# A change to a kernel

A Trainium2 kernel in raw Bass for eight cores. Each change is traced through the code before it is run; then its result is given, and at the end why.

## The inputs

From the reference program:

~~~python
kernel_name = 'mk_seq_preln_d1_jaxref_1024_4da2b6'
~~~

The reference program's inputs, by name, type and shape, before any split over the cores:

~~~text
L0_attn_hidden_states: float32 [8, 2048, 1024]
L0_attn_Wq: float32 [1024, 1024]
L0_attn_bq: float32 [1024]
L0_attn_Wk: float32 [1024, 1024]
L0_attn_bk: float32 [1024]
L0_attn_Wv: float32 [1024, 1024]
L0_attn_bv: float32 [1024]
L0_attn_Wo: float32 [1024, 1024]
L0_attn_bo: float32 [1024]
L0_ffn_wqkv: float32 [2, 1024, 1536]
L0_ffn_q_scale: float32 [2, 64]
L0_ffn_k_scale: float32 [2, 64]
L0_ffn_wo: float32 [2, 512, 1024]
L0_ffn_ln_g: float32 [2, 1024]
L0_ffn_ln_b: float32 [2, 1024]
L0_ffn_w1: float32 [2, 1024, 5460]
L0_ffn_b1: float32 [2, 5460]
L0_ffn_w2: float32 [2, 2730, 1024]
L0_ffn_b2: float32 [2, 1024]
~~~

## The kernel

This version passes the check below. Parts that the changes do not touch are left out, as marked.

~~~python
import contextlib
import numpy as np
import ml_dtypes
import concourse.bass as bass
import concourse.mybir as mybir
from concourse.bass_utils import run_bass_kernel_spmd
F32 = mybir.dt.float32
BF16 = mybir.dt.bfloat16
AF = mybir.ActivationFunctionType
ALU = mybir.AluOpType
AX = mybir.AxisListType
BF = ml_dtypes.bfloat16
N = 2048
DM = 1024
NT = 16
DC = 8
HID = 2730
NU = 22
# ... lines 19 to 42 left out
def _inner_xpos_tables():
# ... lines 44 to 50 left out
    scale = base[None, :] ** power[:, None]
    scale = np.concatenate([scale, scale], -1)
    return (np.cos(freqs) * scale, np.sin(freqs) * scale,
            np.cos(freqs) / scale, np.sin(freqs) / scale)
# ... lines 55 to 134 left out
    def up(self, *key, by=1):
        self.count += by
        self.table[key] = self.count
        return self.handle, by
    def at(self, *key):
        return self.handle, self.table[key] if self.known else 1
# ... lines 141 to 151 left out
def build_program(values, known):
# ... lines 153 to 170 left out
    dw = {nm: nc.dram_tensor(nm, list(sh), F32, kind="ExternalInput").ap()
# ... lines 172 to 177 left out
    def sem(name):
        return Sem(stack.enter_context(nc.semaphore(name)), values.setdefault(name, {}), known)
    def ring(name, n):
        return [sem(f"{name}{i}") for i in range(n)]
    with stack:
        SC = [PSUM("SC0", [128, 1024], F32), PSUM("SC1", [128, 1024], F32)]
        CX = PSUM("CX", [128, 1024], F32)
        FL = PSUM("FL", [128, 1024], F32)
        BANK = [t[:, h * 512:(h + 1) * 512] for t in (SC[0], SC[1], CX, FL) for h in range(2)]
        mats = SB("mats", [128, 640], BF16); matsf = SB("matsf", [128, 256], F32)
        idb, R_OT, R_IT, hsum, mean = [mats[:, i * 128:(i + 1) * 128] for i in range(5)]
        idf, swap = matsf[:, 0:128], matsf[:, 128:256]
# ... lines 190 to 199 left out
        nmean = SB("nmean", [128, 2], F32); nmr = SB("nmr", [128, 2], F32); lnv = SB("lnv", [128, 2], F32); rstd = SB("rstd", [128, 2], F32)
# ... lines 201 to 204 left out
        va = SB("va", [128, NT, 8, 3, 64], BF16, outer)
# ... lines 206 to 208 left out
        hT = SB("hT", [128, DC, N], BF16, outer)
# ... lines 210 to 223 left out
        ctxT = SB("ctxT", [128, DC, N], BF16, outer)
        wvo = SB("wvo", [128, DC, 1024], BF16, outer)
        h0 = SB("h0", [128, 1024], F32, outer)
        fourth = contextlib.ExitStack()
        h0s = [h0, SB("h0b", [128, 1024], F32, fourth)]
# ... lines 229 to 240 left out
        xfT = SB("xfT", [128, DC, 2052], F32, inner)
        xb = SB("xb", [128, DC, 2052], BF16, inner)
# ... lines 243 to 254 left out
        wvi = SB("wvi", [128, DC, 512], BF16, wvi_st)
# ... lines 256 to 258 left out
        hn = SB("hn", [128, DC, 1024], BF16, inner)
# ... lines 260 to 266 left out
        vi = SB("vi", [128, 4, NT, 3, 64], BF16, vst)
# ... lines 268 to 297 left out
        XS = [ctxT.bitcast(F32)[:, i, :] for i in range(8)]
        HT = lambda c, t0, w: hT[:, c, t0:t0 + w]
        XB = lambda c, t0, w: xb[:, c, t0 + (c < 4):t0 + (c < 4) + w]
        XF = lambda c, t0, w: xfT[:, c, t0 + (c < 4):t0 + (c < 4) + w]
        cst = sem("const_loaded"); idl = sem("idb_loaded"); ini = sem("memset_done"); vones = sem("va_ones")
        x_ld = ring("x_loaded", 8)
        bst = sem("row_stats"); rlv = sem("row_lnvar"); rrs = sem("row_rstd"); h_rdy = sem("h_ready")
        h_tp = sem("h_transposed"); hT_ev = sem("hT_evicted")
        wv_ld = ring("wv_loaded", 8); v_mm = sem("v_mm"); v_ev = sem("v_evicted")
        bvr = sem("bv_loaded")
# ... lines 308 to 311 left out
        def sp_ln1(e):
# ... lines 313 to 330 left out
            for t in range(8, NT):
                sp_x_tile(e, t)
        V_ORDER = ([(t, 0) for t in range(4)] + [(t, 1) for t in range(4)]
                   + [(t, h) for t in range(4, NT) for h in range(2)])
        V_STEP = {th: n for n, th in enumerate(V_ORDER)}
        def dve_row_stats(e, ph, t, src):
            if t >= 2:
                e.wait_ge(*h_rdy.at(t - 2) if ph == 0 else h0_rdy.at(t - 2))
            for i in range(2):
                e.bn_stats(bns[:, t % 2, i * 6:(i + 1) * 6],
                           src[:, i * 512:(i + 1) * 512]).then_inc(*bst.up(ph, t, i))
            e.wait_ge(*bst.at(ph, t, 1))
            e.bn_aggr(bnm[:, t % 2, :], bns[:, t % 2, :]).then_inc(*bst.up(ph, t))
            e.wait_ge(*bst.at(ph, t))
            e.tensor_scalar(nmean[:, t % 2:t % 2 + 1], bnm[:, t % 2, 0:1], -1.0, None, ALU.mult,
                            ALU.bypass).then_inc(*bst.up(ph, t, "neg"))
        def act_row_rstd(e, ph, t):
            e.wait_ge(*bst.at(ph, t))
            e.activation(lnv[:, t % 2:t % 2 + 1], bnm[:, t % 2, 1:2], AF.Ln,
                         bias=eps5).then_inc(*rlv.up(ph, t))
            e.wait_ge(*rlv.at(ph, t))
            i = t % 2
            e.activation(rstd[:, i:i + 1], lnv[:, i:i + 1], AF.Exp, scale=-0.5).then_inc(*rrs.up(ph, t))
            e.wait_ge(*bst.at(ph, t, "neg"))
            e.wait_ge(*rrs.at(ph, t))
            e.activation(nmr[:, i:i + 1], rstd[:, i:i + 1], AF.Identity,
                         scale=nmean[:, i:i + 1]).then_inc(*rrs.up(ph, t, "mean"))
            e.wait_ge(*rrs.at(ph, t, "mean"))
        def dve_ln1(e):
# ... lines 360 to 363 left out
            for t in range(NT + 5):
                if t < NT:
                    e.wait_ge(*x_ld[t % 8].at(t))
                    dve_row_stats(e, 0, t, XS[t % 8])
                s, r = divmod(t - 6, 4)
                for j in (2 * s, 2 * s + 1):
                    if r == 0 and 0 <= s < 4:
                        dve_qk_raw(e, 0, j)
                    elif r == 1 and 0 <= s < 4:
                        dve_qk_sin(e, 0, j)
                    elif r == 2 and 0 <= s < 4:
                        dve_qk_max(e, 0, j)
                if 5 <= t < NT + 5:
# ... lines 377 to 381 left out
        def dve_v_evict(e, n):
# ... lines 383 to 385 left out
            e.tensor_tensor(va[:, t, :, 2 * h, :], pairs(BANK[n % 4]), pairs(b_rep[:, h * 512:(h + 1) * 512]),
                            ALU.add).then_inc(*v_ev.up(n))
        def act_ln1(e):
# ... lines 389 to 391 left out
            for t in range(NT + 1):
                if t < NT:
                    i = t % 2
                    act_row_rstd(e, 0, t)
                    if t >= 2:
                        e.wait_ge(*h_tp.at(t - 2))
                    e.activation(h1[i], XS[t % 8], AF.Identity, bias=nmr[:, i:i + 1],
                                 scale=rstd[:, i:i + 1]).then_inc(*h_rdy.up(t))
                if t >= 1:
                    e.wait_ge(*h_tp.at(t - 1))
                    e.copy(hT[:, :, (t - 1) * 128:t * 128],
                           TP1[(t - 1) % 2].rearrange("p (c n) -> p c n", c=DC)).then_inc(*hT_ev.up(t - 1))
            act_bound(e, 0)
        TP1 = [BANK[4].bitcast(BF16), BANK[5].bitcast(BF16)]
        def pool_ln1(e):
            for h in range(2):
                for c in range(0, DC, 2):
                    e.dma_start(wvo[:, c:c + 2, h * 512:(h + 1) * 512],
# ... lines 410 to 423 left out
            for c in range(DC):
                if c == 0:
                    e.wait_ge(*v_mm.at(2 * NT - 1))
                e.dma_start(wvo[:, c, :], dw["wo_r"][c]).then_inc(*wo_ld.up(c, by=16))
        def pe_v(e, n):
# ... lines 429 to 432 left out
            for c in range(DC):
                if t == 0 and c % 2 == 0:
                    e.wait_ge(*wv_ld[4 * h + c // 2].at("wv"))
                i = e.matmul(BANK[n % 4], HT(c, t * 128, 128), wvo[:, c, h * 512:(h + 1) * 512],
                             start=c == 0, stop=c == 7)
            i.then_inc(*v_mm.up(n))
        def pe_ln1(e):
            e.wait_ge(*idl.at("idb"))
            for t in range(NT + 4):
                s, r = divmod(t - 4, 4)
# ... lines 443 to 445 left out
                if t < NT:
# ... lines 447 to 449 left out
                    for c in range(DC):
# ... lines 451 to 453 left out
                if 3 <= t < NT + 3:
                    pe_v(e, 2 * t - 6)
                    pe_v(e, 2 * t - 5)
                if 0 <= s < 4:
                    for j in (2 * s, 2 * s + 1):
                        if r == 0:
                            pe_qk_proj(e, 0, j, 0, 8)
                        elif r == 1:
# ... lines 462 to 464 left out
        qk_mm = sem("qk_mm"); qk_raw = sem("qk_raw"); qk_rot = sem("qk_rot"); qk_sin = sem("qk_sin")
        qk_sq = sem("qk_squared"); qk_nrm = sem("qk_norm"); qk_max = sem("qk_max"); qk_out = sem("qk_out")
        bd_q = sem("bound_qk"); bd_p = sem("bound_prod"); bd_sw = sem("bound_swap")
        bd_m = sem("bound_max"); bd_l = sem("bound_ln"); bd_e = sem("bound_exp"); bd_n = sem("bound_neg")
        wo_ld = sem("wo_loaded")
        FLB = [FL[:, 0:512], FL[:, 512:1024]]
# ... lines 471 to 477 left out
        def pe_qk_proj(e, g, j, c0, c1):
            s, i = divmod(j, 2)
            if c0 == 0:
# ... lines 481 to 484 left out
                elif g >= 1:
                    e.wait_ge(*qk_max.at(g - 1, j + 6))
                    e.wait_ge(*bd_m.at(g - 1))
                if g == 0:
                    e.wait_ge(*hT_ev.at(4 * s + 3))
            for c in range(c0, c1):
# ... lines 491 to 494 left out
        def dve_qk_raw(e, g, j):
            s, i = divmod(j, 2)
# ... lines 497 to 500 left out
            e.tensor_scalar(qraw[i], FLB[i], b, None, ALU.add, ALU.bypass).then_inc(*qk_raw.up(g, j, 0))
            if j >= 2:
                e.wait_ge(*qk_out.at(g, j - 2))
            elif g >= 1:
                e.wait_ge(*qk_out.at(g - 1, j + 6))
            e.scalar_tensor_tensor(t1[i], FLB[i], b, cosO[:, s * 512:(s + 1) * 512], ALU.add,
# ... lines 507 to 510 left out
        def dve_qk_sin(e, g, j):
            s, i = divmod(j, 2)
# ... lines 513 to 515 left out
        def pool_qk_square(e, g, j):
# ... lines 517 to 520 left out
            elif g >= 1:
                e.wait_ge(*qk_nrm.at(g - 1, j + 6))
            e.tensor_tensor(sq[i], qraw[i], qraw[i], ALU.mult).then_inc(*qk_sq.up(g, j))
        def pool_qk_sum(e, g, j):
            s, i = divmod(j, 2)
            e.wait_ge(*qk_sin.at(g, j))
            if g >= 2 and j == 0:
                e.wait_ge(*sc_mm.at(g - 2, 63))
            e.tensor_tensor((qT, kT)[i][g % 2][:, s * 512:(s + 1) * 512], t1[i], t2[i],
                            ALU.add).then_inc(*qk_out.up(g, j))
        def pe_qk_norm(e, g, j):
            e.wait_ge(*qk_sin.at(g, j))
            e.wait_ge(*qk_sq.at(g, j))
            e.matmul(FLB[j % 2], hsum, sq[j % 2], start=True, stop=True).then_inc(*qk_nrm.up(g, j))
        def dve_qk_max(e, g, j):
            s, i = divmod(j, 2)
            e.wait_ge(*qk_nrm.at(g, j))
            if g >= 1 and j == 0:
                e.wait_ge(*bd_q.at(g - 1))
            e.tensor_reduce(qmax[:, 4 * i + s:4 * i + s + 1], FLB[i], AX.X,
                            ALU.max).then_inc(*qk_max.up(g, j))
        def dve_bound(e, g):
            e.wait_ge(*qk_max.at(g, 7))
            if g >= 1:
                e.wait_ge(*bd_p.at(g - 1))
            e.tensor_reduce(qk2, qmax.rearrange("p (i s) -> p i s", i=2), AX.X,
                            ALU.max).then_inc(*bd_q.up(g))
            e.wait_ge(*bd_q.at(g))
            if g >= 1:
                e.wait_ge(*bd_n.at(g - 1))
            e.tensor_tensor(pmax[:, 0:1], qk2[:, 0:1], qk2[:, 1:2], ALU.mult).then_inc(*bd_p.up(g))
            e.wait_ge(*bd_sw.at(g))
            e.tensor_tensor(pmax[:, 1:2], pmax[:, 0:1], FL[:, 0:1], ALU.max).then_inc(*bd_m.up(g))
            e.wait_ge(*bd_e.at(g))
            if g >= 2:
                e.wait_ge(*ex.at(g - 2, 63))
            e.tensor_scalar(negB[:, g % 2:g % 2 + 1], pmax[:, 3:4], -1.0, None, ALU.mult,
                            ALU.bypass).then_inc(*bd_n.up(g))
        def pe_bound(e, g):
            e.wait_ge(*bd_p.at(g))
            e.matmul(FL[:, 0:1], swap, pmax[:, 0:1], start=True, stop=True).then_inc(*bd_sw.up(g))
        def act_bound(e, g):
            e.wait_ge(*bd_m.at(g))
            e.activation(pmax[:, 2:3], pmax[:, 1:2], AF.Ln).then_inc(*bd_l.up(g))
            e.wait_ge(*bd_l.at(g))
            e.activation(pmax[:, 3:4], pmax[:, 2:3], AF.Exp, bias=ln125, scale=0.5).then_inc(*bd_e.up(g))
        sc_mm = sem("scores"); ex = sem("exp"); cx_mm = sem("ctx_mm"); cx_ev = sem("ctx_evicted")
        dn_a = sem("den_a_moved"); dn_b = sem("den_b_moved"); dn_r = sem("den_recip"); cx_out = sem("ctx_out")
        def pe_score(e, g, n):
            s, kc = divmod(n, 16)
            if g >= 1 or n >= 2:
                e.wait_ge(*ex.at(*(g, n - 2) if n >= 2 else (g - 1, n + 62)))
            if n == 0:
                e.wait_ge(*qk_out.at(g, 7))
            for h in range(2):
                p = slice(64 * h, 64 * h + 64)
                m = e.matmul(SC[n % 2][:, h * 512:(h + 1) * 512], kT[g % 2][p, kc * 128:(kc + 1) * 128],
                             qT[g % 2][p, s * 512:(s + 1) * 512], start=True, stop=True)
            m.then_inc(*sc_mm.up(g, n))
        def v_ones(v, t, g, h):
            return v[:, t, g, h:h + 2, :].rearrange("p a d -> p (a d)")
        def pe_ctx(e, g, n):
            s, kc = divmod(n, 16)
            e.wait_ge(*ex.at(g, n))
            for h in range(2):
                if kc == 0 and (g or s):
                    e.wait_ge(*cx_ev.at(*((g, s - 1) if s else (g - 1, 3)), h))
                m = e.matmul(CX[:, h * 512:(h + 1) * 512], v_ones(va, kc, g, h),
                             E[n % 4][:, h * 512:(h + 1) * 512], start=kc == 0, stop=kc == 15)
            if kc == 15:
                m.then_inc(*cx_mm.up(g, s))
        def pe_outer(e):
            e.wait_ge(*v_ev.at(2 * NT - 1))
            e.wait_ge(*vones.at("ones"))
            for g in range(DC):
                for n in range(64):
                    pe_score(e, g, n)
                    if g + 1 < DC:
                        j, r = divmod(n, 7)
                        if r == 2 and j >= 1 and j <= 8:
                            pe_qk_rot(e, g + 1, j - 1)
                        if r == 4 and j >= 1 and j <= 8:
                            pe_qk_norm(e, g + 1, j - 1)
                        if j < 8:
                            c0 = r + 1 if r else 0
# ... lines 606 to 611 stand in the diff
                        if n >= d:
                            pe_ctx(e, g, n - d)
                        elif g >= 1:
                            pe_ctx(e, g - 1, n - d + 64)
            for n in (61, 62, 63):
                pe_ctx(e, 7, n)
        def act_exp(e, g, n):
            if n == 0:
                e.wait_ge(*bd_n.at(g))
            e.wait_ge(*sc_mm.at(g, n))
            e.activation(E[n % 4], SC[n % 2], AF.Exp, bias=negB[:, g % 2:g % 2 + 1],
                         scale=0.125).then_inc(*ex.up(g, n))
        def act_outer(e):
# ... lines 625 to 630 stand in the diff
            before = (g, s - 1) if s else (g - 1, 3) if g else None
            if before:
                e.wait_ge(*dn_r.at(*before, 3))
            e.wait_ge(*cx_ev.at(g, s, 0))
            e.dma_start(lden[0:64, :], CA[64:128, :]).then_inc(*dn_a.up(g, s, by=16))
            e.wait_ge(*cx_ev.at(g, s, 1))
            e.dma_start(lden[64:128, :], CB[0:64, :]).then_inc(*dn_b.up(g, s, by=16))
        def dve_ctx_evict(e, g, s):
            e.wait_ge(*cx_mm.at(g, s))
            if g or s:
                e.wait_ge(*cx_out.at(*(g, s - 1, 1) if s else (g - 1, 3, 1)))
            e.tensor_copy(CA, CX[:, 0:512]).then_inc(*cx_ev.up(g, s, 0))
            e.tensor_copy(CB, CX[:, 512:1024]).then_inc(*cx_ev.up(g, s, 1))
        def dve_ctx_recip(e, g, s, part):
            e.wait_ge(*dn_a.at(g, s))
            e.wait_ge(*dn_b.at(g, s))
            c = slice(part * 128, (part + 1) * 128)
            e.reciprocal(rden[:, c], lden[:, c]).then_inc(*dn_r.up(g, s, part))
        def dve_ctx_scale(e, g, s):
            e.wait_ge(*dn_r.at(g, s, 3))
            for h, c in ((0, CA), (1, CB)):
                p = slice(64 * h, 64 * h + 64)
                e.tensor_tensor(ctxT[p, g, s * 512:(s + 1) * 512], c[p, :], rden[p, :],
                                ALU.mult).then_inc(*cx_out.up(g, s, h))
        def dve_outer(e):
            for g in range(DC):
                for n in range(64):
                    if n % 16 == 2 and (g or n >= 16):
                        dve_ctx_evict(e, *(g, n // 16 - 1) if n >= 16 else (g - 1, 3))
                    if g + 1 < DC:
                        j, r = divmod(n, 7)
                        if r == 0 and j >= 1 and j <= 8:
                            dve_qk_raw(e, g + 1, j - 1)
                        if r == 2 and j >= 1 and j <= 8:
# ... lines 665 to 670 stand in the diff
                        dve_ctx_scale(e, *(g, n // 16 - 1) if n >= 16 else (g - 1, 3))
# ... lines 672 to 677 stand in the diff
        def pool_outer(e):
            for g in range(1, DC):
                for j in range(8):
                    pool_qk_square(e, g, j)
                    pool_qk_sum(e, g, j)
                if g + 3 < DC:
# ... lines 684 to 690 stand in the diff
                e.dma_start(sb, dconst[nm]).then_inc(*tab_ld.up(l, by=16))
        XT = xt + [xt3]
        def sp_x_again(e, t):
            if t >= 4:
                e.wait_ge(*x1_st[t % 4].at(t - 4))
                e.wait_ge(*h0_rdy.at(t - 4))
            e.dma_start(XT[t % 4], x_d[t * 128:(t + 1) * 128, :]).then_inc(*xo_ld[t % 4].up(t, by=16))
        def sp_oproj(e):
            e.wait_ge(*v_ev.at(2 * NT - 1))
            e.dma_start(b_rep, dw["bo_rep"]).then_inc(*bor.up("bo", by=16))
            for g in range(DC):
                for s in range(4):
                    sp_den(e, g, s)
                    if g == 7 and s == 0:
                        e.wait_ge(*qk_out.at(7, 7))
                        e.wait_ge(*qk_nrm.at(7, 7))
                        for t in range(4):
                            sp_x_again(e, t)
                        sp_tables(e, 0)
            for t in range(NT):
                if 4 <= t + 3 < NT:
                    sp_x_again(e, t + 3)
                e.wait_ge(*x1.at(t, 1))
                e.dma_start(x1s_d[t * 128:(t + 1) * 128, :], XT[t % 4]).then_inc(*x1_st[t % 4].up(t, by=16))
        def pool_x_bo(e, t):
            e.wait_ge(*xo_ld[t % 4].at(t))
            e.tensor_tensor(XT[t % 4], XT[t % 4], b_rep, ALU.add).then_inc(*xbo.up(t))
        def pool_oproj(e):
            e.wait_ge(*bor.at("bo"))
            for t in range(4):
                pool_x_bo(e, t)
            e.wait_ge(*cx_mm.at(7, 3))
            e.memset(xfT[:, :, 0:1], 0.0).then_inc(*col0.up("xf"))
            e.memset(xb[:, :, 0:1], 0.0).then_inc(*col0.up("xb"))
            pool_wvi(e, 0)
# ... lines 726 to 790 stand in the diff
        qi_mm = sem("qi_mm"); qi_raw = sem("qi_raw"); qi_rot = sem("qi_rot"); qi_sin = sem("qi_sin")
        qi_sq = sem("qi_squared"); qi_nrm = sem("qi_norm"); qi_ln = sem("qi_norm_ln")
        qi_rn = sem("qi_rnorm"); qi_sum = sem("qi_sum"); qi_out = sem("qi_out")
        nbi = sem("inner_bound")
        def dve_inner_bound(e):
            e.wait_ge(*cst.at("all"))
            e.tensor_scalar(qka, qks, -1.0, None, ALU.mult, ALU.bypass).then_inc(*nbi.up("neg"))
            e.wait_ge(*nbi.at("neg"))
            e.tensor_tensor(qka, qka, qks, ALU.max).then_inc(*nbi.up("abs"))
            e.wait_ge(*nbi.at("abs"))
            e.tensor_reduce(smax, qka.rearrange("p (a d) -> p a d", a=4), AX.X,
                            ALU.max).then_inc(*nbi.up("max"))
            e.wait_ge(*nbi.at("max"))
            e.scalar_tensor_tensor(negBi, smax[:, 0:4:2], -8.0, smax[:, 1:4:2], ALU.mult,
                                   ALU.mult).then_inc(*nbi.up("all"))
        def pool_wvi(e, l):
            for c in range(DC):
                e.dma_start(wvi[:, c, :], dw["wv_i"][l, c]).then_inc(*wvi_ld.up(l, by=16))
        def pool_wqi(e, l, h):
            p, i = divmod(h, 2)
            if h >= 3:
                e.wait_ge(*qi_mm.at(l, (h - 3) // 2, 6 + (h - 3) % 2))
            slot = (8 * l + h) % 3
            e.dma_start(wqi[slot], dw["wqkv_qk"][l, 4 * i + p]).then_inc(*wqi_ld[slot].up(l, h, by=16))
        def pool_woi(e, l):
            e.wait_ge(*si_mm.at(l, 53))
            for p in range(4):
                e.dma_start(woi[:, p, :], dw["wo_i"][l, p]).then_inc(*woi_ld.up(l, by=16))
        def pe_vi(e, l, t):
            if l == 0:
                if t == 0:
                    e.wait_ge(*x1.at(NT - 1, 1))
                e.wait_ge(*xb_rdy.at(t))
            elif t == 0:
                e.wait_ge(*w2_xb.at(l - 1, 0, 7, 1))
            elif t == 8:
                e.wait_ge(*w2_xb.at(l - 1, 1, 7, 1))
            if t >= 4:
                e.wait_ge(*(vi_evA, vi_evB)[t % 2].at(l, t - 4))
            for c in range(DC):
                if t == 0 and c == 0:
                    e.wait_ge(*wvi_ld.at(l))
                m = e.matmul(BANK[t % 4], XB(c, t * 128, 128), wvi[:, c, :], start=c == 0, stop=c == 7)
            m.then_inc(*vi_mm.up(l, t))
        def vi_parts(t):
            return vi[:, :, t, 0:3:2, :], BANK[t % 4].rearrange("p (h a d) -> p a h d", h=2, a=4)
        def dve_vi(e, l, t):
            e.wait_ge(*vi_mm.at(l, t))
            e.tensor_copy(*vi_parts(t)).then_inc(*vi_evA.up(l, t))
        def act_vi(e, l, t):
            e.wait_ge(*vi_mm.at(l, t))
            e.copy(*vi_parts(t)).then_inc(*vi_evB.up(l, t))
        def prev_pair(l, p, j):
            return (l, p, j - 2) if j >= 2 else (l, p - 1, j + 6) if p else (l - 1, 3, j + 6) if l else None
        def pe_qi_proj(e, l, p, j, c0, c1):
            s, i = divmod(j, 2)
            before = prev_pair(l, p, j)
            if c0 == 0:
# ... lines 849 to 855 stand in the diff
                    e.wait_ge(*xb_rdy.at(4 * s + 3))
                elif p == 0 and l == 1 and s >= 2:
                    e.wait_ge(*w2_xb.at(l - 1, 1, 7, 1))
                if before:
                    e.wait_ge(*qi_ln.at(*before))
                    e.wait_ge(*qi_sin.at(*before))
            for c in range(c0, c1):
                m = e.matmul(FLB[i], wqi[(8 * l + 2 * p + i) % 3][:, c * 128:(c + 1) * 128], XB(c, s * 512, 512),
                             start=c == 0, stop=c == 7)
            if c1 == 8:
                m.then_inc(*qi_mm.up(l, p, j))
        def dve_qi_raw(e, l, p, j):
            s, i = divmod(j, 2)
            before = prev_pair(l, p, j)
            e.wait_ge(*qi_mm.at(l, p, j))
            if before:
                e.wait_ge(*qi_sq.at(*before))
                e.wait_ge(*qi_out.at(*before))
            e.tensor_copy(qri[i], FLB[i]).then_inc(*qi_raw.up(l, p, j, 0))
            e.scalar_tensor_tensor(u1[i], FLB[i], (qs_sb, ks_sb)[i][:, l:l + 1],
                                   (cq8, ckb)[i][:, s * 512:(s + 1) * 512], ALU.mult,
                                   ALU.mult).then_inc(*qi_raw.up(l, p, j))
        def pe_qi_rot(e, l, p, j):
            e.wait_ge(*qi_raw.at(l, p, j))
            e.matmul(FLB[j % 2], R_IT, qri[j % 2], start=True, stop=True).then_inc(*qi_rot.up(l, p, j))
        def dve_qi_sin(e, l, p, j):
            s, i = divmod(j, 2)
            before = prev_pair(l, p, j)
            e.wait_ge(*qi_rot.at(l, p, j))
            if before:
                e.wait_ge(*qi_sum.at(*before))
            e.scalar_tensor_tensor(u2[i], FLB[i], (qsr_sb, ksr_sb)[i][:, l:l + 1],
                                   (sq8, skb)[i][:, s * 512:(s + 1) * 512], ALU.mult,
                                   ALU.mult).then_inc(*qi_sin.up(l, p, j))
        def dve_qi_square(e, l, p, j):
            before = prev_pair(l, p, j)
            e.wait_ge(*qi_raw.at(l, p, j, 0))
            if before:
                e.wait_ge(*qi_nrm.at(*before))
            e.tensor_tensor(sqi[j % 2], qri[j % 2], qri[j % 2], ALU.mult).then_inc(*qi_sq.up(l, p, j))
        def pe_qi_norm(e, l, p, j):
            e.wait_ge(*qi_sin.at(l, p, j))
            e.wait_ge(*qi_sq.at(l, p, j))
            e.matmul(FLB[j % 2], hsum, sqi[j % 2], start=True, stop=True).then_inc(*qi_nrm.up(l, p, j))
        def act_qi_rnorm(e, l, p, j):
            before = prev_pair(l, p, j)
            e.wait_ge(*qi_nrm.at(l, p, j))
            if before:
                e.wait_ge(*qi_out.at(*before))
            e.activation(rn[j % 2], FLB[j % 2], AF.Ln, bias=eps18).then_inc(*qi_ln.up(l, p, j))
            e.wait_ge(*qi_ln.at(l, p, j))
            e.activation(rn[j % 2], rn[j % 2], AF.Exp, scale=-0.5).then_inc(*qi_rn.up(l, p, j))
        def pool_qi_sum(e, l, p, j):
            e.wait_ge(*qi_sin.at(l, p, j))
            e.tensor_tensor(u1[j % 2], u1[j % 2], u2[j % 2], ALU.add).then_inc(*qi_sum.up(l, p, j))
        def dve_qi_out(e, l, p, j):
            s, i = divmod(j, 2)
            e.wait_ge(*qi_rn.at(l, p, j))
            e.wait_ge(*qi_sum.at(l, p, j))
            if p >= 2 and j == 0:
                e.wait_ge(*si_mm.at(l, 18 * (p - 1) - 1))
            e.tensor_tensor((qi, ki)[i][p % 2][:, s * 512:(s + 1) * 512], u1[i], rn[i],
                            ALU.mult).then_inc(*qi_out.up(l, p, j))
        VI_STEPS = [(2 * i, 2 * i + 1) for i in range(6)] + [(12 + i,) for i in range(4)]
        def pe_vi_phase(e, l):
            for i, tiles in enumerate(VI_STEPS):
                if i >= 2:
                    pe_qi_norm(e, l, 0, i - 2)
                pe_vi(e, l, tiles[0])
                if i < 8:
                    pe_qi_proj(e, l, 0, i, 0, 8)
                for t in tiles[1:]:
                    pe_vi(e, l, t)
                if 1 <= i <= 8:
                    pe_qi_rot(e, l, 0, i - 1)
        def dve_vi_phase(e, l):
            if l == 0:
                for t in (12, 13, 14, 15):
                    e.wait_ge(*x1_st[t % 4].at(t))
            e.wait_ge(*tab_ld.at(l))
# ... lines 936 to 956 left out
        si_mm = sem("inner_scores"); ei = sem("inner_exp"); msk = sem("inner_masked")
        ci_mm = sem("inner_ctx_mm"); ci_ev = sem("inner_ctx_evicted"); di_l = sem("inner_den_ln")
        di_r = sem("inner_den_recip"); ci_out = sem("inner_ctx_out")
        wi_mm = sem("inner_wo_mm"); wi_add = sem("inner_wo_added"); wi_xb = sem("inner_wo_xb")
        wi_xa = sem("inner_wo_xb_act")
        def unit(M):
            p, m = divmod(M, 18)
# ... lines 964 to 972 left out
        def pe_iscore(e, l, M):
# ... lines 974 to 981 left out
            for kc, q0, n, col, w in parts:
                for h in range(2):
                    r = slice(64 * h, 64 * h + 64)
                    q = s * 512 + q0
                    i = e.matmul(SC[M % 2][:, h * 512 + col:h * 512 + col + n],
# ... lines 987 to 989 left out
        def act_iexp(e, l, M):
# ... lines 991 to 994 left out
            src = SC[M % 2].rearrange("p (h n) -> p h n", h=2)
            e.activation(exps(M)[:, :, 0:width], src[:, :, 0:width], AF.Exp,
                         bias=negBi[:, l:l + 1]).then_inc(*ei.up(l, M))
# ... lines 998 to 1008 left out
        def pe_ictx(e, l, M):
# ... lines 1010 to 1013 left out
            for k, (kc, q0, n, col, w) in enumerate(parts):
                first, final = m == FIRST_UNIT[s], m == LAST_UNIT[s] and k == len(parts) - 1
                for h in range(2):
                    e.matmul(CX[64 * h:64 * h + 64, q0:q0 + n], vi[:, p, kc, 2 * h, :],
                             exps(M)[:, h, col:col + n], start=first, stop=final)
                for h in range(2):
                    i = e.matmul(CX[64 * h:64 * h + 64, 512 + q0:512 + q0 + n], ones,
# ... lines 1021 to 1023 left out
        def dve_ictx_evict(e, l, p, s):
# ... lines 1025 to 1030 left out
            e.tensor_copy(CAi, CX[:, 0:512]).then_inc(*ci_ev.up(l, p, s, 0))
            e.tensor_copy(CBi, CX[:, 512:1024]).then_inc(*ci_ev.up(l, p, s))
        def act_irecip(e, l, p, s):
# ... lines 1034 to 1040 left out
            e.activation(rdi, rdi, AF.Exp, scale=-1.0).then_inc(*di_r.up(l, p, s))
# ... lines 1042 to 1051 left out
        def pe_iwo(e, l, s, c):
# ... lines 1053 to 1058 left out
            elif s or c >= 2:
# ... lines 1060 to 1064 left out
        def dve_iwo_add(e, l, s, c):
            e.wait_ge(*wi_mm.at(l, s, c))
            x = xfT[:, c, 1 + s * 512:1 + (s + 1) * 512]
            e.tensor_tensor(x, FLB[c % 2], x, ALU.add).then_inc(*wi_add.up(l, s, c))
        def pool_iwo_cast(e, l, s, c):
            e.wait_ge(*wi_add.at(l, s, c))
            sl = slice(1 + s * 512, 1 + (s + 1) * 512)
            e.tensor_copy(xb[:, c, sl], xfT[:, c, sl]).then_inc(*wi_xb.up(l, s, c))
        def act_iwo_cast(e, l, c):
            e.wait_ge(*wi_add.at(l, 1, c))
            e.copy(xb[:, c, 513:1025], xfT[:, c, 513:1025]).then_inc(*wi_xa.up(l, c))
        def pe_iattn(e, l):
            for M in range(72 + 3):
                if M < 72:
                    p, m = divmod(M, 18)
                    pe_iscore(e, l, M)
                    i, odd = divmod(m, 2)
# ... lines 1082 to 1098 left out
        def dve_iattn(e, l):
            for M in range(72):
                p, m = divmod(M, 18)
                i, odd = divmod(m, 2)
# ... lines 1103 to 1127 left out
        def act_iattn(e, l):
            for M in range(72):
                p, m = divmod(M, 18)
                i, odd = divmod(m, 2)
# ... lines 1132 to 1151 left out
        def pool_iattn(e, l):
            for M in range(72):
                p, m = divmod(M, 18)
                i, odd = divmod(m, 2)
# ... lines 1156 to 1169 left out
        ln_x2 = sem("ln_squared"); ln_sm = sem("ln_sums"); ln_sx = sem("ln_sum_x"); ln_mu = sem("ln_mean"); ln_ms = sem("ln_mean_sq")
        ln_vr = sem("ln_var"); ln_ln = sem("ln_var_ln"); ln_rs = sem("ln_rstd")
        ln_xc = sem("ln_centered"); ln_xd = sem("ln_centered_dve"); ln_xm = sem("ln_scaled"); hn_rdy = sem("hn_ready")
        def act_square(e, l, s, c):
# ... lines 1174 to 1176 left out
            elif l:
                e.wait_ge(*ln_sm.at(l - 1, 3))
            e.activation(x2[c], XF(c, s * 512, 512), AF.Square).then_inc(*ln_x2.up(l, s, c))
        def ln_bank(s):
            return FL if s in (0, 3) else CX
        def pe_ln_sums(e, l, s, part):
# ... lines 1183 to 1186 left out
            for c in range(DC):
# ... lines 1188 to 1194 left out
        def dve_ln_var(e, l, s):
# ... lines 1196 to 1202 left out
            e.scalar_tensor_tensor(rs[s % 2], ps[:, 512:1024], 1e-5, rs[s % 2], ALU.add,
# ... lines 1204 to 1209 left out
        def act_ln_rstd(e, l, s):
# ... lines 1211 to 1213 left out
            e.activation(rs[s % 2], rs[s % 2], AF.Exp, scale=-0.5).then_inc(*ln_rs.up(l, s))
# ... lines 1215 to 1244 left out
        def act_ln_out(e, l, ms, k):
# ... lines 1246 to 1249 left out
            e.activation(hn[:, c, (s % 2) * 512:(s % 2 + 1) * 512], ln_xcb(ms, k), AF.Identity,
                         bias=lnb_sb[:, l, c:c + 1], scale=lng_sb[:, l, c:c + 1]).then_inc(*hn_rdy.up(l, s, c))
        def pe_iwo_rest(e, l):
            for c in range(DC):
# ... lines 1254 to 1321 left out
        w1_ld = ring("w1_loaded", 5); f_a = sem("ffn_a"); f_g = sem("ffn_g"); f_gl = sem("ffn_gelu")
        f_h = sem("ffn_h"); w2_ld = ring("w2_loaded", 5); w2_mm = sem("ffn_out"); w2_add = sem("ffn_added")
        w2_xb = sem("ffn_xb"); w2_hd = sem("ffn_w2_half"); h2_z = sem("h2_zero")
# ... lines 1325 to 1332 left out
        def pool_w1(e, l, ms, k):
            u, i = divmod(k, 2)
            if ms == 0 and 5 <= k < 8:
                e.wait_ge(*si_mm.at(l, 71))
            elif ms == 0 and k >= 8 or ms and k >= 5:
                v, h = divmod(k - (8 if ms == 0 and k < 13 else 5), 2)
                e.wait_ge(*(f_a, f_g)[h].at(l, ms, v, 1))
            elif ms:
                e.wait_ge(*f_a.at(l, 0, NU - 1, 1))
            src = dw["w1l_t"][l, 0] if u == NU - 1 else dw[("w1a_t", "w1g_t")[i]][l, u]
            e.dma_start(w1[w1_slot(ms, k)], src).then_inc(*w1_sem(ms, k).up("w1", l, ms, k, by=16))
        def pool_w2(e, l, ms, k):
# ... lines 1345 to 1347 left out
            elif ms:
# ... lines 1349 to 1352 left out
            gq, hb = divmod(k, 2)
            e.dma_start(w2[slot], dw["w2_t"][l, gq][:, hb * 1408:(hb + 1) * 1408]).then_inc(
                *w2_ld[slot].up(l, ms, k, by=16))
        def pe_ffn_unit(e, l, ms, n):
            u, hf = FFN_ORDER[ms][n]
            for i, f in ((0, f_a), (1, f_g))[:1 if u == NU - 1 else 2]:
                k = 2 * u + i
                ps = SC[i][:, n % 2 * 512:(n % 2 + 1) * 512]
# ... lines 1361 to 1364 left out
                elif ms == 0:
                    e.wait_ge(*ei.at(l, 71))
                for c in range(DC):
# ... lines 1368 to 1372 left out
        def act_ffn_unit(e, l, ms, n):
            u, hf = FFN_ORDER[ms][n]
            b = slice(n % 2 * 512, (n % 2 + 1) * 512)
            if n >= 2:
                e.wait_ge(*f_h.at(l, ms, *FFN_ORDER[ms][n - 2]))
            if u < NU - 1:
                e.wait_ge(*f_g.at(l, ms, u, hf))
                e.activation(gg[n % 2], SC[1][:, b], AF.Gelu,
                             bias=b1g_sb[:, l, u:u + 1]).then_inc(*f_gl.up(l, ms, u, hf))
            else:
                e.wait_ge(*f_a.at(l, ms, u, hf))
                e.activation(gg[n % 2][0:64, :], SC[0][64:128, b], AF.Gelu,
                             bias=b1g_sb[64:128, l, u:u + 1]).then_inc(*f_gl.up(l, ms, u, hf))
        def dve_ffn_unit(e, l, ms, n):
            u, hf = FFN_ORDER[ms][n]
            b = slice(n % 2 * 512, (n % 2 + 1) * 512)
            e.wait_ge(*f_gl.at(l, ms, u, hf))
            e.wait_ge(*f_a.at(l, ms, u, hf))
            r = slice(0, 64 if u == NU - 1 else 128)
            if u == NU - 1:
                e.wait_ge(*h2_z.at(l))
            e.scalar_tensor_tensor(h2[r, u, hf * 512:(hf + 1) * 512], SC[0][r, b], b1a_sb[r, l, u:u + 1],
                                   gg[n % 2][r, :], ALU.add, ALU.mult).then_inc(*f_h.up(l, ms, u, hf))
        FIN_UNITS = tuple(range(4, 44, 5))
        xr = [xb.rearrange("p c n -> p (c n)").bitcast(F32)[:, t * 1024:(t + 1) * 1024] for t in range(8)]
        xr_ld, o_st = x_ld, xo_ld + x1_st
        f_tp = sem("out_transposed"); f_o = sem("out_added")
# ... lines 1400 to 1423 left out
        def pool_ffn_in(e, l, ms):
            if ms == 0:
                for k in range(8, W1_TILES):
# ... lines 1427 to 1429 left out
                    elif k < 24:
                        pool_iwo_cast(e, l, 3, k - 16)
                    elif k < 29:
                        pool_w2(e, l, ms, k - 24)
                    elif k == 29:
# ... lines 1435 to 1439 left out
        def w2_bank(gq, hf):
            return (CX, FL)[gq % 2][:, hf * 512:(hf + 1) * 512]
        def pe_ffn_out(e, l, ms):
            for gq in range(DC):
                if gq >= 2:
                    e.wait_ge(*w2_add.at(l, ms, gq - 2, 1))
                elif l and ms:
                    e.wait_ge(*f_o.at(6 + gq, 1))
                elif ms:
                    e.wait_ge(*w2_add.at(l, 0, gq + 6, 1))
                else:
                    e.wait_ge(*ln_vr.at(l, 3))
                for hb in range(2):
# ... lines 1453 to 1455 left out
                    for hf in range(2):
# ... lines 1457 to 1464 left out
                        elif hf == 1:
                            m.then_inc(*w2_hd.up(l, ms, k))
                w2_mm.up(l, ms, gq, by=0)
        def dve_ffn_out(e, l, ms):
            for gq in range(DC):
                for hf in range(2):
                    e.wait_ge(*w2_mm.at(l, ms, gq, hf))
                    n = 1 + ms * 1024 + hf * 512
                    x = xfT[:, gq, n:n + 512]
                    e.scalar_tensor_tensor(x, w2_bank(gq, hf), b2_sb[:, l, gq:gq + 1], x, ALU.add,
                                           ALU.add).then_inc(*w2_add.up(l, ms, gq, hf))
# ... lines 1476 to 1483 left out
        def pool_ffn_out(e, l, ms):
            for gq in range(DC):
                for hf in range(2):
                    if ms == 0:
                        pool_ln_center(e, l, 1, 2 * gq + hf)
                    if l == 0:
                        e.wait_ge(*w2_add.at(l, ms, gq, hf))
                        n = 1 + ms * 1024 + hf * 512
                        e.tensor_copy(xb[:, gq, n:n + 512],
                                      xfT[:, gq, n:n + 512]).then_inc(*w2_xb.up(l, ms, gq, hf))
# ... lines 1494 to 1505 left out
            elif l == 0:
# ... lines 1507 to 1509 left out
        def sp_xr(e, t):
            if t >= 8:
                e.wait_ge(*o_st[t % 8].at("out", t - 8))
            e.dma_start(xr[t % 8], x1s_d[t * 128:(t + 1) * 128, :]).then_inc(*xr_ld[t % 8].up("x1", t, by=16))
        def sp_final(e):
# ... lines 1515 to 1517 left out
            for t in range(NT):
# ... lines 1519 to 1523 left out
            for t in range(8, NT):
                e.wait_ge(*o_st[t % 8].at("out", t))
        def fin_bank(t):
            return (CX, FL)[t % 2] if t < 8 else (SC[0], SC[1], CX, FL)[t % 4]
        def pe_final_tile(e, t):
            if t == 0:
                e.wait_ge(*w2_add.at(1, 0, 7, 1))
            elif t == 8:
                e.wait_ge(*f_h.at(1, 1, NU - 1, 1))
                e.wait_ge(*w2_add.at(1, 1, 7, 1))
            if 2 <= t < 8:
                e.wait_ge(*f_o.at(t - 2, 1))
            elif t >= 12:
                e.wait_ge(*f_o.at(t - 4, 1))
            for c in range(DC):
                m = e.transpose(fin_bank(t)[:, c * 128:(c + 1) * 128],
                                xfT[:, c, 1 + t * 128:1 + (t + 1) * 128], idf)
            m.then_inc(*f_tp.up(t))
        def dve_final_tile(e, t):
            e.wait_ge(*xr_ld[t % 8].at("x1", t))
            e.wait_ge(*f_tp.at(t))
            for h in range(2):
                sl = slice(h * 512, (h + 1) * 512)
                e.tensor_tensor(xr[t % 8][:, sl], fin_bank(t)[:, sl], xr[t % 8][:, sl],
                                ALU.add).then_inc(*f_o.up(t, h))
        def pe_final(e):
            for t in range(8, NT):
                pe_final_tile(e, t)
        def dve_final(e):
            for t in range(8, NT):
                dve_final_tile(e, t)
        with nc.Block() as block:
# ... lines 1556 to 1569 left out
            def _(e):
# ... lines 1571 to 1573 left out
                dve_oproj(e)
# ... lines 1575 to 1637 left out
~~~

## The check

Each version is built for the chip and then run in the instruction-level simulator with its race detector on. The run must end, and the outputs must be finite and agree with the reference within bounds. A version can fail by a data race, a semaphore race, a deadlock, NaN or inf, wrong values, a read of memory that it has not written, or a refusal by the build. The simulator fills memory that was never written with NaN and refuses most reads of bytes that still belong to an earlier tile. The race detector takes semaphore waits and drains, with what follows from them, as order. Queue order serves between TensorE's matmuls and transposes, except in the row-tile case below; on another engine it does not order a compute instruction's write after an earlier compute instruction's read, whatever the distance. It also counts as data races, when nothing orders them, two engines on one PSUM bank and 32-partition quadrant, reads included; two matmuls from different row tiles of one tiling mode into one bank and quadrant; and two Pool instructions in which different Q7 cores both read or both write the same 16 partitions, the cores being counted from each operand's start partition. A wait on an engine's compute instruction covers its earlier compute instructions. Most reads of SBUF or PSUM bytes last written under another tensor's name are refused, padding included.

## Change 1, to the kernel above

~~~diff
--- before.py
+++ after.py
@@ -606,6 +606,8 @@
                             pe_qk_proj(e, g + 1, j, c0, r + 2)
                         if n == 63:
                             pe_bound(e, g + 1)
+                    elif n >= 32:
+                        pe_wo_part(e, n - 32)
                     r = n % 16
                     behind = (3, 2) if r == 1 else () if r == 2 else (3,)
                     for d in behind:
@@ -625,6 +627,8 @@
             for g in range(DC):
                 for n in range(64):
                     act_exp(e, g, n)
+                    if g == 7 and n == 52:
+                        act_h0(e, 0)
                 if g + 1 < DC:
                     act_bound(e, g + 1)
         def sp_den(e, g, s):
@@ -665,6 +669,8 @@
                             dve_qk_sin(e, g + 1, j - 1)
                         if r == 4 and j >= 1 and j <= 8:
                             dve_qk_max(e, g + 1, j - 1)
+                    elif n >= 36 and n % 4 == 0:
+                        dve_x1(e, *divmod(n // 4 - 9, 2))
                     if n % 16 in (6, 8, 10, 12) and (g or n >= 16):
                         dve_ctx_recip(e, *(g, n // 16 - 1) if n >= 16 else (g - 1, 3), n % 16 // 2 - 3)
                     if n % 16 == 13 and (g or n >= 16):
@@ -672,6 +678,7 @@
                 if g + 1 < DC:
                     dve_bound(e, g + 1)
             dve_ctx_evict(e, 7, 3)
+            dve_x1(e, 3, 1)
             for part in range(4):
                 dve_ctx_recip(e, 7, 3, part)
             dve_ctx_scale(e, 7, 3)
@@ -684,7 +691,7 @@
                     pool_wqk(e, g + 3)
         bor = sem("bo_loaded"); xbo = sem("x_plus_bo"); wo_mm = sem("wo_mm"); x1 = sem("x1_sum")
         x1_st = ring("x1_stored", 4); xo_ld = ring("x_again", 4); h0_rdy = sem("h0_ready"); h0_tp = sem("h0_transposed")
-        xf_ev = sem("xf_evicted"); xb_rdy = sem("xb_ready"); col0 = sem("col0_zero")
+        xf_ev = sem("xf_evicted"); xf_evd = sem("xf_evicted_dve"); xb_rdy = sem("xb_ready"); col0 = sem("col0_zero")
         tab_ld = sem("tables_loaded")
         def sp_tables(e, l):
             for sb, nm in ((cq8, "cq8"), (sq8, "sq8"), (ckb, "ckb"), (skb, "skb")):
@@ -726,65 +733,94 @@
             e.wait_ge(*cx_out.at(7, 3, 1))
             for h in range(3):
                 pool_wqi(e, 0, h)
-            for t in range(1, NT + 3):
-                if 4 <= t < NT:
+            for t in range(4, NT + 4):
+                if t < NT:
                     pool_x_bo(e, t)
-                if t >= 3:
-                    e.wait_ge(*xf_ev.at(t - 3, 1))
-                    n = 1 + (t - 3) * 128
-                    e.tensor_copy(xb[:, :, n:n + 128], xfT[:, :, n:n + 128]).then_inc(*xb_rdy.up(t - 3))
+                e.wait_ge(*xf_ev.at(t - 4))
+                e.wait_ge(*xf_evd.at(t - 4))
+                n = 1 + (t - 4) * 128
+                e.tensor_copy(xb[:, :, n:n + 128], xfT[:, :, n:n + 128]).then_inc(*xb_rdy.up(t - 4))
+        def pe_wo_part(e, i):
+            t, r = divmod(i, 8)
+            h, c0 = divmod(2 * r, 8)
+            bank = FL[:, h * 512:(h + 1) * 512]
+            if c0 == 0:
+                if t:
+                    e.wait_ge(*x1.at(t - 1, h))
+                elif h == 0:
+                    e.wait_ge(*bd_m.at(7))
+                    e.wait_ge(*cx_out.at(7, 0, 1))
+                    e.wait_ge(*wo_ld.at(DC - 1))
+            for c in (c0, c0 + 1):
+                m = e.matmul(bank, ctxT[:, c, t * 128:(t + 1) * 128],
+                             wvo[:, c, h * 512:(h + 1) * 512], start=c == 0, stop=c == 7)
+            if c0 == 6:
+                m.then_inc(*wo_mm.up(t, h))
         def pe_oproj(e):
-            for t in range(NT + 2):
+            for t in range(4, NT + 4):
                 if t < NT:
                     for h in range(2):
-                        if t >= 2:
+                        if t >= 6:
                             e.wait_ge(*x1.at(t - 2, h))
                         if t % 4 == 0 and h == 0:
                             e.wait_ge(*cx_out.at(7, t // 4, 1))
                         for c in range(DC):
-                            if t == 0 and h == 0:
-                                e.wait_ge(*wo_ld.at(DC - 1))
                             m = e.matmul(SC[t % 2][:, h * 512:(h + 1) * 512], ctxT[:, c, t * 128:(t + 1) * 128],
                                          wvo[:, c, h * 512:(h + 1) * 512], start=c == 0, stop=c == 7)
                         m.then_inc(*wo_mm.up(t, h))
-                if t >= 2:
-                    e.wait_ge(*h0_rdy.at(t - 2))
-                    if t >= 4:
-                        e.wait_ge(*xf_ev.at(t - 4, 1))
-                    elif t == 2:
-                        e.wait_ge(*cx_ev.at(7, 3, 1))
-                    for c in range(DC):
-                        m = e.transpose((CX, FL)[t % 2][:, c * 128:(c + 1) * 128],
-                                        h0s[t % 2][:, c * 128:(c + 1) * 128], idf)
-                    m.then_inc(*h0_tp.up(t - 2))
-        def dve_oproj(e):
-            for t in range(NT):
+                u = t - 4
+                e.wait_ge(*h0_rdy.at(u))
+                if u >= 2:
+                    e.wait_ge(*xf_ev.at(u - 2))
+                    e.wait_ge(*xf_evd.at(u - 2))
+                elif u == 1:
+                    e.wait_ge(*x1.at(3, 1))
+                else:
+                    e.wait_ge(*cx_ev.at(7, 3, 1))
+                for c in range(DC):
+                    m = e.transpose((CX, FL)[u % 2][:, c * 128:(c + 1) * 128],
+                                    h0s[u % 2][:, c * 128:(c + 1) * 128], idf)
+                m.then_inc(*h0_tp.up(u))
+        def dve_x1(e, t, h):
+            if h == 0:
                 e.wait_ge(*xbo.at(t))
-                for h in range(2):
-                    e.wait_ge(*wo_mm.at(t, h))
-                    sl = slice(h * 512, (h + 1) * 512)
-                    e.tensor_tensor(XT[t % 4][:, sl], SC[t % 2][:, sl], XT[t % 4][:, sl],
-                                    ALU.add).then_inc(*x1.up(t, h))
+            e.wait_ge(*wo_mm.at(t, h))
+            sl = slice(h * 512, (h + 1) * 512)
+            src = FL if t < 4 else SC[t % 2]
+            e.tensor_tensor(XT[t % 4][:, sl], src[:, sl], XT[t % 4][:, sl], ALU.add).then_inc(*x1.up(t, h))
+            if h and t != 3:
                 e.wait_ge(*x1.at(t, 1))
                 dve_row_stats(e, 1, t, XT[t % 4])
+        def xf_part(t, i):
+            n = 1 + t * 128
+            return (xfT[:, 4 * i:4 * i + 4, n:n + 128],
+                    (CX, FL)[t % 2][:, i * 512:(i + 1) * 512].rearrange("p (c n) -> p c n", c=4))
+        def dve_xf(e, t):
+            e.wait_ge(*h0_tp.at(t))
+            e.tensor_copy(*xf_part(t, 1)).then_inc(*xf_evd.up(t))
+        def dve_oproj(e):
+            dve_row_stats(e, 1, 3, XT[3])
+            for t in range(4, NT + 4):
+                if t < NT:
+                    dve_x1(e, t, 0)
+                    dve_x1(e, t, 1)
+                dve_xf(e, t - 4)
+        def act_h0(e, t):
+            i = t % 2
+            act_row_rstd(e, 1, t)
+            if t == 1:
+                e.wait_ge(*cx_out.at(7, 3, 1))
+            if t >= 2:
+                e.wait_ge(*h0_tp.at(t - 2))
+            e.activation(h0s[i], XT[t % 4], AF.Identity, bias=nmr[:, i:i + 1],
+                         scale=rstd[:, i:i + 1]).then_inc(*h0_rdy.up(t))
         def act_oproj(e):
-            for t in range(NT + 2):
+            for t in range(1, NT + 2):
                 if t < NT:
-                    i = t % 2
-                    act_row_rstd(e, 1, t)
-                    if t == 1:
-                        e.wait_ge(*cx_out.at(7, 3, 1))
-                    if t >= 2:
-                        e.wait_ge(*h0_tp.at(t - 2))
-                    e.activation(h0s[i], XT[t % 4], AF.Identity, bias=nmr[:, i:i + 1],
-                                 scale=rstd[:, i:i + 1]).then_inc(*h0_rdy.up(t))
+                    act_h0(e, t)
                 if t >= 2:
                     e.wait_ge(*h0_tp.at(t - 2))
-                    for i in range(2):
-                        n = 1 + (t - 2) * 128
-                        e.copy(xfT[:, 4 * i:4 * i + 4, n:n + 128],
-                               (CX, FL)[t % 2][:, i * 512:(i + 1) * 512].rearrange(
-                                   "p (c n) -> p c n", c=4)).then_inc(*xf_ev.up(t - 2, i))
+                    e.copy(*xf_part(t - 2, 0)).then_inc(*xf_ev.up(t - 2))
         wvi_ld = sem("wvi_loaded"); wqi_ld = ring("wqi_loaded", 3)
         woi_ld = sem("woi_loaded")
         vi_mm = sem("vi_mm"); vi_evA = sem("vi_evicted_a"); vi_evB = sem("vi_evicted_b")
@@ -849,7 +885,9 @@
                 if j < 2:
                     e.wait_ge(*wqi_ld[(8 * l + j % 2 + 2 * p) % 3].at(l, 2 * p + i))
                     if p == 0:
-                        e.wait_ge(*(w2_add.at(l - 1, 1, 7, 1) if l else xf_ev.at(NT - 1, 1)))
+                        e.wait_ge(*(w2_add.at(l - 1, 1, 7, 1) if l else xf_ev.at(NT - 1)))
+                        if l == 0:
+                            e.wait_ge(*xf_evd.at(NT - 1))
                 if j < 2 and p == 0 and l == 0:
                     e.wait_ge(*xb_rdy.at(3))
                 elif p == 0 and l == 0:
~~~

### Trace

1. Hunks in order.
 - pe_outer: for g=7, n=32..63 calls pe_wo_part (FL, wvo, ctxT).
 - act_outer: act_h0(0) after exp(7,52), writing h0.
 - dve_outer: dve_x1 at n=36,40,..,60, reading FL and writing XT; dve_x1(3,1) after the last evict.
 - New semaphore xf_evd.
 - pool_oproj: range 4..19, two waits, cast of tile t-4.
 - pe_oproj: tiles 4..15 in SC, transposes of u=t-4 into CX/FL.
 - DVE/ACT: xf copy split by half; row stats of tile 3 moved; act_h0 factored out.
 - pe_qi_proj: waits on xf_ev(15) and xf_evd(15).

2. Is FL free when the first output projection writes it? At n=32, i=0, t=0, h=0 waits `bd_m.at(7)`. The bd_m(7) instruction is the DVE read of `FL[:, 0:1]`, after every qk_max(7,j) on DVE, and a wait covers the engine's earlier instructions. That covers both halves. At g=7 there is no qk projection or bound, so FL has no other user.

3. Are the operands of those matmuls written? t=0..3 reads ctxT columns 0..511, all c. `cx_out.at(7, 0, 1)` covers g=7, s=0 and the earlier g. wvo waits `wo_ld.at(DC - 1)`, the full count of the eight loads. Later scales write columns 512 on, disjoint bytes.

4. Trips of pe_wo_part: i=0..3 is (0,0), i=4..7 is (0,1), i=8 (n=40) is (1,0), which waits x1(0,0); i=28 (n=60) is (3,1), waiting x1(2,1); i=31 (n=63) ends (3,1). DVE: n=36 gives divmod(0,2)=(0,0), n=40 (0,1), n=44 (1,0), n=60 (3,0), and (3,1) after the loop. Each FL half is one 2 KiB bank; PE writes half 1 while DVE reads half 0, and returns to half 0 only after x1. No bank meets two engines.

5. Can these interleavings deadlock? PE at n=32 waits cx_out(7,0,1). Its source cx_mm(7,0) is issued at n=17 (r=1 does n-3=14 and n-2=15), and DVE's scale stands at n=29, needing only SP's den moves. x1(0,0) needs wo_mm(0,0), issued at n=35. PE n=56 waits x1(2,0), DVE n=52, needing wo_mm(2,0) from n=51. Those are all backwards in program order.

6. xbo(0..3): SP loads the four x tiles after sp_den(7,0), Pool adds b_rep after pool_outer and before its `cx_mm.at(7, 3)` wait. So Pool does not stand behind the end of attention for tiles 0..3.

7. DVE at n=56 runs row stats of tile 2, waiting h0_rdy(0). ACT issues act_h0(0) after exp 52; it needs bst(1,0) from DVE n=40 and scores up to 52. PE reaches score 52 after x1(1,0), DVE n=44; the wait on x1(1,1) at i=20 is met by DVE n=48. No cycle.

8. h0(0) is now written during attention. h0 is its own tensor in `outer`, beside wvo and outside `fourth`; the tensor that needs attention's scratch gone is h0b, and t=1 still waits `cx_out.at(7, 3, 1)`. Allocation lines after h0b are partly left out; the printed lines show no second tenant. rstd and nmr slot 0 are next written for tile 2, after bst(1,2), which DVE produced after h0_rdy(0).

9. dve_x1 skips the wait and stats for t=3, and dve_oproj starts with `dve_row_stats(e, 1, 3, XT[3])` without `x1.at(3, 1)`. Is the same-engine read of XT[3] ordered? Between stand the recips and dve_ctx_scale, which waits `dn_r.at(7, 3, 3)`, a DVE instruction later than x1(3,1); a wait covers earlier ones. h0_rdy(1), after cx_out(7,3,1), orders it again. The missing line is replaced by these two.

10. pe_oproj start: t=4 writes SC[0], t=5 SC[1], with no x1 wait. The last readers are exp(7,62) and exp(7,63); pe_ctx waited ex for both before. From t=6, x1(t-2,h) guards the reuse. Transpose u=0 into CX waits cx_ev(7,3,1); u=1 into FL waits x1(3,1), covering x1(3,0); u>=2 waits both evictions of u-2.

11. Steady state, t=6: Pool adds tile 6 after casting tile 1, which needs xf_ev(1) (ACT trip 3) and xf_evd(1) (DVE trip 5). DVE x1(6) needs wo_mm(6), which needs x1(4). Stats 6 wait h0_rdy(4); ACT's h0(4) waits h0_tp(2), which PE issues in trip 6 after wo_mm(6), h0_rdy(2) and the evictions of 0. Then DVE xf(2). SP's reload of tile 6 in its trip 3 waits x1_st(2) and h0_rdy(2). No loop.

12. Tail: t=16..19 leave only transposes 12..15, DVE copies 12..15 and Pool casts 12..15; ACT copies tile 15 at t=17. Each has its producer.

13. The split copy: ACT takes `[:, 0:512]`, c=0..3; DVE takes 512..1023, c=4..7: different banks at once, and different xfT bytes. The Trainium skill's PSUM page says that different banks do not collide. Fp32 reads by ACT and DVE are legal. Pool waits both semaphores before its cast.

14. Is xfT free for DVE's first copy? h0_tp(0) follows all attention matmuls on PE, and DVE passed h0_rdy(1), hence cx_out(7,3,1). Attention scratch is finished.

15. Next phase: qi projection into FL waits xf_ev(15) and xf_evd(15), covering tile 14 in CX too. pe_vi into SC waits `x1.at(NT - 1, 1)`. xf_ev keys lost their half index; every printed use is updated, and uses in omitted lines cannot be seen.

16. Forecast: no fault found. The riskiest access is the stats read of XT[3], closed by `e.wait_ge(*dn_r.at(g, s, 3))` in dve_ctx_scale and by h0_rdy(1). What remains is the early h0 write against omitted allocations. A pass is expected.

Verdict before the run: it passes the check (chance of passing: 85 in 100).

### Result

The version passed the check. It also gave the right result on a Trainium2 chip.

## Why change 1 passed

A near version deadlocked:

~~~text
DeadlockException: Deadlock detected!
simulate(): machine quiescent with 5 timeline(s) still parked — deadlock:
  Core 0: DVE waits for PL, PL waits for DVE.
  Core 0: DVE is stuck at I-15052 (EventSemaphore, just before kernel.py:791): x_plus_bo (Sem162) is 4 and must be >= 5. PL I-21217 (TensorTensor, kernel.py:724) would add 1, but comes 3 instructions after I-21214, where PL is stuck; 11 more instructions would add to it.
[cut]
~~~

From that version to this one:

~~~diff
--- before.py
+++ after.py
@@ -734,12 +734,11 @@
             for h in range(3):
                 pool_wqi(e, 0, h)
-            for t in range(1, NT + 3):
-                if 4 <= t < NT:
+            for t in range(4, NT + 4):
+                if t < NT:
                     pool_x_bo(e, t)
-                if t >= 3:
-                    e.wait_ge(*xf_ev.at(t - 3))
-                    e.wait_ge(*xf_evd.at(t - 3))
-                    n = 1 + (t - 3) * 128
-                    e.tensor_copy(xb[:, :, n:n + 128], xfT[:, :, n:n + 128]).then_inc(*xb_rdy.up(t - 3))
+                e.wait_ge(*xf_ev.at(t - 4))
+                e.wait_ge(*xf_evd.at(t - 4))
+                n = 1 + (t - 4) * 128
+                e.tensor_copy(xb[:, :, n:n + 128], xfT[:, :, n:n + 128]).then_inc(*xb_rdy.up(t - 4))
         def pe_wo_part(e, i):
             t, r = divmod(i, 8)
~~~

The easiest place to break is the cycle between DVE and Pool once DVE evicts half of each transposed tile. In `dve_oproj`, trip t runs `dve_x1(e, t, 0)`, which waits `xbo.at(t)`, and only afterwards `dve_xf(e, t - 4)`, which raises `xf_evd`. So the eviction of tile 0 stands behind Pool's bias add of tile 4.

Pool's loop `for t in range(4, NT + 4)` keeps the same distance: `pool_x_bo(e, t)` comes first, then `e.wait_ge(*xf_evd.at(t - 4))`. Pool therefore supplies tile 4 before it asks for tile 0's eviction, and later trips repeat this.

The near version cast tile t - 3. At t = 3 it waited for `xf_evd.at(0)` before `pool_x_bo(e, 4)`, while DVE waited for that add. The message fits: `x_plus_bo` is 4 and must be >= 5, the fifth add being tile 4. That add, I-21217, comes 3 instructions after the stuck I-21214, likely the `xf_evd` wait, with the cast and the `xo_ld` wait between. The 11 further instructions are tiles 5 to 15.

The rule comes from the code: of two in-order queues that wait for each other, one must issue what the other needs before its own wait.

The trace in hindsight. Step 11 decided it: it puts Pool's add of tile 6 right after the cast of tile 1, whose `xf_evd(1)` comes from DVE trip 5, so neither engine waits ahead. It did this for a middle trip only; the first trip, tile 4 against tile 0, where the near version stopped, was not walked. The step named as riskiest, the stats read of XT[3], was sound too: `dn_r.at(7, 3, 3)` and `h0_rdy(1)` both stand before it. Step 8 on h0's neighbours and step 15 on omitted uses of `xf_ev` rested on left-out lines; the simulator pass settles both for the checker, and the correct chip result agrees.

To carry over. When an eviction is moved onto an engine that also waits for another engine's per-tile work, compare the tile offsets of both loops and walk the first trip: the supplier must issue tile t before it waits for the eviction placed behind tile t.
